# A change to a kernel

A Trainium2 kernel in raw Bass. Each change is traced through the code before it is run; then its result is given, and at the end why.

## The inputs

From the reference program:

~~~python
kernel_name = 'mk_hybrid_d1_jaxref_r8_b95f43'
~~~

The reference program's inputs, by name, type and shape:

~~~text
L0_attn_a_x: float32 [16, 256, 128]
L0_attn_a_Wq: float32 [128, 128]
L0_attn_a_Wk: float32 [128, 128]
L0_attn_a_Wv: float32 [128, 128]
L0_attn_a_Wbeta: float32 [64, 128]
L0_attn_a_bbeta: float32 [64]
L0_attn_a_Wmix: float32 [64, 128]
L0_attn_a_bmix: float32 [64]
L0_attn_a_Wout: float32 [128, 128]
L0_attn_a_bout: float32 [128]
L0_attn_a_ln_g: float32 [128]
L0_attn_a_ln_b: float32 [128]
L0_attn_b_Wq: float32 [128, 128]
L0_attn_b_bq: float32 [128]
L0_attn_b_Wk: float32 [128, 8]
L0_attn_b_bk: float32 [8]
L0_attn_b_Wv: float32 [128, 8]
L0_attn_b_bv: float32 [8]
L0_attn_b_Wo: float32 [128, 128]
L0_attn_b_bo: float32 [128]
L0_ffn_Wg: float32 [8, 128, 512]
L0_ffn_Wu: float32 [8, 128, 512]
L0_ffn_Wd: float32 [8, 512, 128]
~~~

## The kernel

This version passes the check below. Parts that the changes do not touch are left out, as marked.

~~~python
from collections import namedtuple
from contextlib import ExitStack
import numpy as np
import concourse.bass as bass
from concourse import mybir
F32 = mybir.dt.float32
F32R = mybir.dt.float32r
BF16 = mybir.dt.bfloat16
ALU = mybir.AluOpType
ACT = mybir.ActivationFunctionType
AX = mybir.AxisListType
P = 128
NSEQ, SEQ, C = 16, 256, 128
TOK = 512
SUB = TOK // P
NT = NSEQ * SEQ // TOK
SPT = TOK // SEQ
HA, DA, MA = 32, 4, 2
HB, DB = 16, 8
NE, FFN = 8, 512
# ... lines 21 to 24 left out
NG, NJ = 4, 4
RG = 32
MASKED = -1e30
UNITS = 12
# ... lines 29 to 34 stand in the diff
    eye = np.eye(P, dtype=np.float32)
    c["ident"] = eye
    pos = np.arange(SEQ, dtype=np.float32)
    inv = (1.0 / 10000.0 ** (np.arange(DA // 2, dtype=np.float32) / (DA // 2))).astype(np.float32)
    d = np.arange(P) // HA
    ang = pos[None, :] * inv[d % (DA // 2)][:, None]
# ... lines 41 to 83 left out
C_B = CPOS["cos_b"][0]
C_MASK = CPOS["mask_rows"][0]
# ... lines 86 to 113 stand in the diff
          ("stack", 1, 1): (15, 1, 2), ("sums", 0, 0): (20, 1, 2), ("sums", 0, 1): (21, 1, 2),
          ("ot", 0): (22, 1, 2), ("out", 0): (23, 1, 2), ("sums", 1, 0): (27, 1, 2), ("sums", 1, 1): (27, 2, 1),
          ("ot", 1): (28, 1, 2), ("out", 1): (29, 1, 2), "fturn": (33, 2, 2)}
# ... lines 117 to 123 left out
def side_cells():
# ... lines 125 to 134 left out
    for s in range(2 * NT):
        put(ffn_slot(s) + BACK_CELL[0], BACK_CELL[1], BACK_CELL[2], ("back", s))
    return found
CELLS, EARLIER, _seen = {}, {}, {}
for (_g, _point, _bank), _key in sorted(side_cells().items(), key=lambda x: x[0]):
    if _key not in CELLS.setdefault((_g, _point), []):
        CELLS[_g, _point].append(_key)
# ... lines 142 to 148 stand in the diff
def after(eng, sem, n):
    if n > 0:
        eng.wait_ge(sem, n)
def program(nc, a_x, a_Wq, a_Wk, a_Wv, a_Wbeta, a_bbeta, a_Wmix, a_bmix, a_Wout, a_bout, a_ln_g, a_ln_b,
            b_Wq, b_bq, b_Wk, b_bk, b_Wv, b_bv, b_Wo, b_bo, f_Wg, f_Wu, f_Wd, consts, out):
    ctx = ExitStack()
    with ctx:
        def sb(name, shape, dt=F32):
            return ctx.enter_context(nc.sbuf_tensor(name, shape, dt))
        def sem(name):
            return ctx.enter_context(nc.semaphore(name))
        def sems(prefix, names):
            return namedtuple(prefix, names)(*[sem(f"{prefix}_{n}") for n in names.split()])
        def spread(ap, n):
            return bass.AP(ap.tensor, ap.offset, [ap.ap[0], [0, n], ap.ap[1]])
        def r3(ap, n):
            return ap.rearrange("p (a b) -> p a b", a=n)
        psum = [ctx.enter_context(nc.psum_tensor(f"bank{i}", [P, 512], F32))[:, :] for i in range(4)]
        pair = ctx.enter_context(nc.psum_tensor("pair", [P, 2, 512], F32))[:, :, :]
        fbank = psum[0:3]
        dbank = psum[3]
        sbank = [pair[:, 0, :], pair[:, 1, :], ctx.enter_context(nc.psum_tensor("single", [P, 512], F32))[:, :]]
        abank = ctx.enter_context(nc.psum_tensor("abank", [P, 512], F32))[:, :]
        X = sb("X", [P, NT, SUB, C])
        CST = sb("CST", [P, C_MASK])
        def cst(name):
            at, w = CPOS[name]
# ... lines 176 to 182 left out
        GB = sb("GB", [P, 4, C])
# ... lines 184 to 186 left out
        BA = sb("BA", [P, 2, MA])
        BMIXD = sb("BMIXD", [P, 2])
        SELR = sb("SELR", [P, 2 * NJ + 4, P], F32R)
        MASKB = sb("MASKB", [P, 3, P], BF16)
        WBH = sb("WBH", [P, 4, P], F32R)
        WBL = sb("WBL", [P, 4, P], F32R)
        WVH = sb("WVH", [P, DB], F32R)
        WVL = sb("WVL", [P, DB], F32R)
        NormT = namedtuple("NormT", "ST MV VE RSTD NM NB")
        def norm_tiles(tag):
# ... lines 197 to 203 stand in the diff
        W = sb("W", [P, WRING, 2, 3, FFN], F32R)
# ... lines 205 to 211 stand in the diff
        kept_w = nc.dram_tensor("kept_w", [NE, P, 2 * 3 * FFN], F32)
        kept_sel = nc.dram_tensor("kept_sel", [P, len(SELS) * P], F32)
        arena = -(-nc.sbuf_base // 64) * 64
        at = {"now": arena}
        def take(name, *shape, dt=F32):
            t = nc.alloc_sbuf_tensor_at(name, [P, *shape], dt, offset=at["now"])
# ... lines 218 to 224 left out
        S = take("S", MA, 5, TOK)
# ... lines 226 to 230 left out
        R1 = take("R1", 2, TOK)
        R2 = take("R2", 2, TOK)
# ... lines 233 to 235 left out
        U = take("U", 2, TOK)
        EX = take("EX", 2, TOK)
        Y = here("Y", u_at, TOK)
        Z = here("Z", u_at + 4 * TOK, SUB, C)
        ZN = here("ZN", u_at + 8 * TOK, SUB, C)
        PQ = take("PQ", TOK)
        TB = take("TB", MA, TOK)
# ... lines 243 to 246 left out
        WS = take("WS", 2, 3, FFN)
# ... lines 248 to 262 left out
        KST = take("KST", TOK, dt=F32R)
# ... lines 264 to 273 left out
        b_end = at["now"]
        assert max(a_end, b_end) <= nc.sbuf_usable_end, (a_end, b_end, nc.sbuf_usable_end)
        ld = sems("ld", "x0 x1 x tables masks sel0 sel wa wb ba bb raw0 raw1")
        pr = sems("prep", "wt wtc la ones wb mask wout ba bmix bqkr bqk zero wh wl wld")
        kept = [sem(f"kept{i}") for i in range(WRING)]
# ... lines 279 to 285 stand in the diff
        F = sems("f", "gate up sil half mul hh hl hlv down ys back done")
        stored = sem("stored")
        def proj_done(t, name):
            return A.proj, len(PROJ) * t + PROJ.index(name) + 1
        def proj_read(t, name):
            if name in ROPED:
                return A.roped, 4 * t + ROPED.index(name) + 1
            if name in GATED:
                return A.gated, 3 * t + GATED.index(name) + 1
            return A.valued, DA * t + int(name[1]) + 1
# ... lines 296 to 304 left out
        def by_sub(ap):
            return ap.rearrange("p (s c) -> p s c", s=SUB)
# ... lines 307 to 326 stand in the diff
            else:
                eng.wait_ge(wfull[x % WRING], 16 * len([y for y in range(NE, x + 1) if y % WRING == x % WRING]))
        def consumed(key):
            if key[0] == "back":
                return F.done, key[1] + 1
# ... lines 332 to 371 left out
        def _(sp):
# ... lines 373 to 404 left out
            for x in range(NE, 2 * NT * NE):
# ... lines 406 to 410 left out
                sp.dma_start(w_slot(x), kept_w[x % NE]).then_inc(wfull[x % WRING], 16)
                if x % NE == 4 and x // NE > NT:
                    t = x // NE - NT - 1
                    sp.wait_ge(F.done, NT + t + 1)
                    sp.dma_start(o_tok[:, t], X[:, t, :, :]).then_inc(stored, 16)
            sp.wait_ge(F.done, 2 * NT)
            sp.dma_start(o_tok[:, NT - 1], X[:, NT - 1, :, :]).then_inc(stored, 16)
            sp.wait_ge(stored, 16 * NT)
        @block.gpsimd
        def _(g):
            def norm_rs(s, t, m):
                g.wait_ge(s.mv, SUB * (m + 1))
                after(g, s.rs, m)
                g.tensor_scalar(t.VE[:, :], t.MV[:, :, 1], LN_EPS, None, ALU.add).then_inc(s.ve, 1)
# ... lines 425 to 428 left out
                g.tensor_tensor(t.NM[:, :], t.MV[:, :, 0], t.RSTD[:, :], ALU.mult).then_inc(s.nm, 1)
                g.wait_ge(s.nm, m + 1)
                g.tensor_scalar(t.NB[:, :], t.NM[:, :], -1.0, None, ALU.mult).then_inc(s.nb, 1)
# ... lines 432 to 438 stand in the diff
                for k in ks:
# ... lines 440 to 490 stand in the diff
                    norm_rs(n_in, TIN, NT + t)
                if r == -12:
                    g.wait_ge(n_in.xn, SUB * (NT + t + 1))
                    if t == 0:
                        g.wait_ge(ld.bb, 48)
                    g.tensor_tensor(X[:, t, :, :], X[:, t, :, :], spread(GB[:, 3, :], SUB), ALU.add).then_inc(B.biased, 1)
                if r in (-6, -5):
# ... lines 498 to 504 left out
                    g.tensor_tensor(QK[:, i, :], B1[:, i, :], B2[:, i, :], ALU.add).then_inc((B.u_q, B.u_k)[i], 1)
# ... lines 506 to 517 stand in the diff
                half = DB // 2
# ... lines 519 to 521 left out
                if slot == first + 1:
                    g.tensor_copy(hd(1)[:, :, 0:half], wq[:, :, half:DB]).then_inc(pr.wb, 1)
                    g.tensor_copy(hd(1)[:, :, half:DB], wq[:, :, 0:half]).then_inc(pr.wb, 1)
                if slot == first + 2:
                    g.tensor_copy(hd(2), spread(WKB[:, :], HB)).then_inc(pr.wb, 1)
                if slot == first + 3:
                    g.tensor_copy(hd(3)[:, :, 0:half], spread(WKB[:, half:DB], HB)).then_inc(pr.wb, 1)
                    g.tensor_copy(hd(3)[:, :, half:DB], spread(WKB[:, 0:half], HB)).then_inc(pr.wb, 1)
# ... lines 530 to 533 left out
                if slot == first + 5:
                    g.wait_ge(pr.wb, 8)
                    g.tensor_tensor(WBL[:, :, :], WB[:, :, :], WBH[:, :, :].bitcast(F32),
                                    ALU.subtract).then_inc(pr.wb, 1)
                    g.tensor_tensor(WVL[:, :], WVB[:, :], WVH[:, :].bitcast(F32), ALU.subtract).then_inc(pr.wb, 1)
                if slot == first + 6:
                    g.wait_ge(ld.masks, 16)
                    for k in range(2):
                        g.tensor_copy(MASKB[:, k, :], MRAW[:, k, :]).then_inc(pr.mask, 1)
                    g.tensor_copy(MASKB[:, 2, :], ident).then_inc(pr.mask, 1)
# ... lines 544 to 547 left out
                if slot == first + 8:
                    br = lambda k: BQKR[:, k, :].rearrange("p (h d) -> p h d", d=DB)
                    bq = BRAW[:, 0:C].rearrange("p (h d) -> p h d", d=DB)
                    g.tensor_copy(BQKR[:, 0, :], BRAW[:, 0:C]).then_inc(pr.bqkr, 1)
                    g.tensor_copy(br(1)[:, :, 0:half], bq[:, :, half:DB]).then_inc(pr.bqkr, 1)
                    g.tensor_copy(br(1)[:, :, half:DB], bq[:, :, 0:half]).then_inc(pr.bqkr, 1)
# ... lines 554 to 560 stand in the diff
                    g.memset(VF[:, :, :], 0.0).then_inc(pr.zero, 1)
            g.memset(ONES[:, :], 1.0).then_inc(pr.ones, 1)
            g.memset(HALF[:, :], -0.5).then_inc(pr.ones, 1)
            g.wait_ge(ld.ba, 80)
# ... lines 565 to 571 stand in the diff
                for t, r in b_tiles(slot):
# ... lines 573 to 575 left out
        def _(act):
            def norm_apply(s, t, m, dst, src):
                act.wait_ge(s.nb, m + 1)
                for k in range(SUB):
                    act.activation(dst[:, k, :], src(k), ACT.Identity, bias=t.NB[:, k:k + 1],
                                   scale=t.RSTD[:, k:k + 1]).then_inc(s.xn, 1)
# ... lines 582 to 599 stand in the diff
                act.activation(XTH[:, s % 2, :], bank, ACT.Copy).then_inc(n_f.hi, 1)
            def in_hi(m, bank):
                act.wait_ge(n_in.tp, m + 1)
                if m < NT:
                    after(act, A.proj, len(PROJ) * m)
                else:
                    act.wait_ge(A.proj, len(PROJ) * NT)
                    after(act, B.v_ready, m - NT)
                act.activation(XH[:, :], bank, ACT.Copy).then_inc(n_in.hi, 1)
            def weights_hi(x):
                act.wait_ge((ld.raw0, ld.raw1)[x % 2], 48 * (x // 2 + 1))
                if x >= WRING:
                    act.wait_ge(F.down, FC * (x - WRING + 1))
# ... lines 613 to 655 stand in the diff
                act.wait_ge(B.t_ready, m + 1)
                if m >= PT_RING // 2:
                    act.wait_ge(B.pv, pv_of(m - PT_RING // 2))
                at = 2 * m % PT_RING
                act.activation(PT[:, at:at + 2, :], pair, ACT.Exp, scale=DB ** -0.5).then_inc(B.t_used, 1)
# ... lines 661 to 669 stand in the diff
                    i = r + 5
                    act.wait_ge((B.u_q, B.u_k)[i], t + 1)
                    after(act, B.kst_ready, t)
                    act.activation(QKH[:, i, :], QK[:, i, :], ACT.Copy).then_inc(B.hi, 1)
                for j, at in enumerate((-3, -2, -2, -1)):
                    if r == at:
                        act.wait_ge(B.st_ready, NJ * t + j + 1)
                        after(act, B.q2_ready, 4 * t)
                        act.activation(QST[:, j, :], sbank[B_CELL[f"qst{j}"][2]], ACT.Copy).then_inc(B.st_used, 1)
                if r == -1:
                    act.wait_ge(B.kst_ready, t + 1)
                    after(act, B.t_ready, 12 * t)
                    act.activation(KST[:, :], sbank[B_CELL["kst"][2]], ACT.Copy).then_inc(B.kst_used, 1)
# ... lines 683 to 707 left out
            for k in range(6):
                w = P if k in (0, 1, 2, 5) else HA * MA
                act.wait_ge(pr.wt, k + 1)
                act.activation(WT[:, k, 0:w], [*psum, *sbank][k][:, 0:w], ACT.Copy).then_inc(pr.wtc, 1)
            act.wait_ge(pr.ba, 1)
            act.activation(BA[:, :, :], abank[:, 0:2 * MA].rearrange("p (a m) -> p a m", a=2), ACT.Copy,
                           scale=0.5).then_inc(pr.ba, 1)
            act.wait_ge(pr.bmix, 2)
            for slot in range(G_FIRST, G_LAST + 1):
# ... lines 717 to 722 left out
                n = unit_of(slot - 1)
                if n is not None:
                    hidden_hi(n)
                for t, r in a_tiles(slot):
# ... lines 727 to 737 stand in the diff
                    act.wait_ge(pr.bqk, 1)
                    act.activation(BQK[:, :], abank[:, 0:4], ACT.Copy).then_inc(pr.bqk, 1)
        @block.tensor
        def _(pe):
            SQ, SL, SK, SKL, SKONE, SID = 0, 1, 2 * NJ, 2 * NJ + 1, 2 * NJ + 2, 2 * NJ + 3
# ... lines 743 to 746 left out
            def gate(n):
# ... lines 748 to 752 left out
                after(pe, F.mul, n - 1)
                w = x % WRING
                split_product(fbank[2 * n % 3], W[:, w, 0, 0, cols], W[:, w, 1, 0, cols], XTH[:, s % 2, :],
                              XTL[:, s % 2, :]).then_inc(F.gate, 1)
# ... lines 757 to 763 stand in the diff
            def down(n):
                s, x, cols = n // UNIT, n // FC, slice(n % FC * P, (n % FC + 1) * P)
                low_done(pe, n)
                if n % UNIT == 0:
                    after(pe, F.ys, s)
                w = x % WRING
                split_product(dbank, W[:, w, 0, 2, cols], W[:, w, 1, 2, cols], HH[:, n % HRING, :],
                              HL[:, n % HRING, :], start=(n % UNIT == 0),
                              stop=(n % UNIT == UNIT - 1)).then_inc(F.down, 1)
            def turn(s, m, dst, src):
                pe.wait_ge(s.xn, SUB * (m + 1))
                for k in range(SUB):
                    x = pe.transpose(dst[:, k * P:(k + 1) * P], src[:, k, :], ident)
                x.then_inc(s.tp, 1)
            def back(s, dst):
                pe.wait_ge(F.ys, s + 1)
# ... lines 780 to 802 left out
            def denominators(t, dst):
                pe.wait_ge(A.prod0, 5 * t + 1)
                pe.wait_ge(A.prod1, 5 * t + 1)
# ... lines 806 to 810 left out
                x.then_inc(A.den, 1)
            def weights(t, m, dst):
                pe.wait_ge(A.wgt, t + 1)
# ... lines 814 to 816 left out
                x.then_inc(A.rep, 1)
            def project_z(t, dst):
                pe.wait_ge(A.y, t + 1)
                for k in range(SUB):
                    cols = slice(k * P, (k + 1) * P)
                    x = pe.matmul(dst[:, cols], Y[:, cols], WOUT[:, :], start=True, stop=True)
# ... lines 823 to 829 stand in the diff
                    denominators(t, dst)
                elif name in ("rep0", "rep1"):
                    weights(t, int(name[3]), dst)
                elif name == "z":
# ... lines 834 to 836 left out
            def rows(t, b, i):
                if (b, i) == (0, 0):
                    pe.wait_ge(B.kst_used, t + 1)
                    pe.wait_ge(B.st_used, NJ * (t + 1))
# ... lines 841 to 843 left out
                ks = [KST[g * RG:(g + 1) * RG, b * SEQ:(b + 1) * SEQ] for g in groups]
# ... lines 845 to 852 left out
                else:
                    half = (units[0] - NG) % 2
# ... lines 855 to 862 left out
            def cols(t, b, i):
                n = SPT * t + b
                z, w = i // 3, i % 3
                q2 = Q2[:, b, 2 * z:2 * z + 2, :]
                if i == 0:
                    pe.wait_ge(B.q2_used, 2 * (n + 1))
                rg = lambda g: slice(g * RG, (g + 1) * RG)
                if w < 2:
# ... lines 871 to 874 left out
                    for x in range(2):
                        m = pe.matmul(r3(pair[:, x, :], 2)[:, :, 0:P], MASKB[:, 2, :], spread(MASKB[:, 1, :], 2),
                                      start=False, stop=True, skip_group_check=True)
                else:
                    key = lambda g: KST[rg(g), b * SEQ + P:(b + 1) * SEQ]
# ... lines 880 to 892 stand in the diff
                if not last:
# ... lines 894 to 905 left out
            def turn_sums(n, a, dst):
                pe.wait_ge(B.os, 2 * (n + 1))
                for j in range(NJ):
                    at = (j % 2) * SEQ + a * P
                    m = pe.transpose(dst[:, j * P:(j + 1) * P], OS[:, j // 2, at:at + P], ident)
                m.then_inc(B.turn, 1)
# ... lines 912 to 933 left out
            def project_b(t, i, dst):
                pe.wait_ge(n_in.lo, NT + t + 1)
                split_product(dst, WBH[:, i, :], WBL[:, i, :], XH[:, :], XL[:, :]).then_inc(B.proj, 1)
# ... lines 937 to 948 left out
            def key_stack(t, bk):
                pe.wait_ge(B.lo, 2 * (t + 1))
                pe.matmul(bk, SELR[:, SK, :], QKH[:, 1, :], start=True, stop=False)
                pe.matmul(bk, SELR[:, SKL, :], QKL[:, 1, :], start=False, stop=False)
# ... lines 953 to 959 stand in the diff
                    project_v(dst)
                elif name == "kst":
                    key_stack(t, dst)
                elif name == "fturn":
                    turn(n_f, NT + t, dst, XNF)
# ... lines 965 to 1040 left out
        def _(v):
            def norm_stats(s, t, m, src):
# ... lines 1043 to 1045 left out
                v.wait_ge(s.st, SUB * (m + 1))
# ... lines 1047 to 1049 left out
            def norm_lo(s, m, src, hi, lo):
                v.wait_ge(s.hi, m + 1)
                v.tensor_tensor(lo, src, hi.bitcast(F32), ALU.subtract).then_inc(s.lo, 1)
            def gated_half(n):
                gated = SG[:, n % 2, :]
                v.wait_ge(F.sil, n + 1)
                v.scalar_tensor_tensor(gated, gated, 1.0, fbank[2 * n % 3], ALU.add, ALU.mult).then_inc(F.half, 1)
# ... lines 1057 to 1073 stand in the diff
                v.tensor_tensor(x, x, by_sub(bank), ALU.add).then_inc(F.done, 1)
            def rope_part(t, k, name, table, dst):
                v.wait_ge(*proj_done(t, name))
                after(v, (A.u_k, A.u_q)[k], t)
                after(v, A.y, t)
# ... lines 1079 to 1091 stand in the diff
                                ALU.mult).then_inc(A.valued, 1)
            def scan(t, m, c):
                v.wait_ge(A.beta, t + 1)
                if c < 4:
                    v.wait_ge(*proj_read(t, f"v{c}"))
                after(v, A.den, t)
                after(v, A.num, 2 * t)
                v.tensor_tensor_scan(S[:, m, c, :], BETA[:, m, :], KV[:, c, :], 0.0, ALU.mult,
                                     ALU.add).then_inc(A.scan, 1)
            def product(t, c):
                v.wait_ge(A.scan, 10 * t + SCANS.index((0, c)) + 1)
                v.wait_ge(A.phi_q, t + 1)
                v.tensor_tensor(S[:, 0, c, :], S[:, 0, c, :], PQ[:, :], ALU.mult).then_inc(A.prod0, 1)
            def weighted(t, m):
                v.wait_ge(A.rs, 2 * t + m + 1)
                v.wait_ge(A.num, 2 * t + m + 1)
# ... lines 1108 to 1175 stand in the diff
                after(v, B.nml, 2 * (n - 1))
                v.wait_ge(B.row_ready, 6 * n + i + 1)
                k = ROW_PAIRS[i][0]
                if k < NG:
                    dst, src = NM[:, b, 0, NJ * k:NJ * (k + 2)], pair.rearrange("p x (j c) -> p (x j) c", j=NJ)
                else:
                    g, half = (k - NG) // 2, (k - NG) % 2
                    dst = r3(NM[:, b, 1, NJ * g:NJ * (g + 2)], 2)[:, :, 2 * half:2 * half + 2]
                    src = pair.rearrange("p x (j c) -> p x j c", j=2)
                v.tensor_reduce(dst, src, AX.X, ALU.max, negate=True).then_inc(B.row_used, 1)
# ... lines 1186 to 1273 left out
            for c in range(DA):
                v.tensor_copy(dh(4 + c), spread(hd(2)[:, c, :], DA)).then_inc(pr.la, 1)
            for m in range(MA):
                hm = WT[:, 3, 0:HA * MA].rearrange("p (h m) -> p m h", m=MA)
                v.tensor_copy(dh(8 + m), spread(hm[:, m, :], DA)).then_inc(pr.la, 1)
            hm = WT[:, 4, 0:HA * MA].rearrange("p (h m) -> p m h", m=MA)
            for b in range(SPT):
                dst = LA[:, 10 + b, :].rearrange("p (b m h) -> p b m h", b=SPT, m=MA)
                for m in range(MA):
                    v.tensor_tensor(dst[:, b, m, :], hm[:, m, :], hm[:, 1 - m, :], ALU.subtract).then_inc(pr.la, 1)
# ... lines 1284 to 1286 left out
            v.tensor_tensor(LAL[:, :, :], LA[:, :, :], LAH[:, :, :].bitcast(F32), ALU.subtract).then_inc(pr.la, 1)
            v.tensor_scalar(WOUT[:, :], WT[:, 5, :], 0.5, None, ALU.mult).then_inc(pr.wout, 1)
            v.wait_ge(pr.ba, 2)
            v.tensor_tensor(BMIXD[:, 0:1], BA[:, 1, 0:1], BA[:, 1, 1:2], ALU.subtract).then_inc(pr.bmix, 1)
            v.wait_ge(pr.bmix, 1)
            v.tensor_scalar(BMIXD[:, 1:2], BMIXD[:, 0:1], cst("sign"), None, ALU.mult).then_inc(pr.bmix, 1)
# ... lines 1293 to 1307 stand in the diff
                    side_a(t, r)
                for t, r in b_tiles(slot):
                    side_b(t, r)
                for s in range(2 * NT):
                    if slot == ffn_slot(s) + BACK_CELL[0]:
                        residual(s, sbank[BACK_CELL[2]])
# ... lines 1314 to 1321 stand in the diff
_INS = ["L0_attn_a_" + n for n in "x Wq Wk Wv Wbeta bbeta Wmix bmix Wout bout ln_g ln_b".split()] + \
       ["L0_attn_b_" + n for n in "Wq bq Wk bk Wv bv Wo bo".split()] + ["L0_ffn_" + n for n in "Wg Wu Wd".split()]
# ... lines 1324 to 1342 left out
~~~

## The check

Each version is built for the chip and then run in the instruction-level simulator with its race detector on. The run must end, and the outputs must be finite and agree with the reference within bounds. A version can fail by a data race, a semaphore race, a deadlock, NaN or inf, wrong values, a read of memory that it has not written, or a refusal by the build. The simulator fills memory that was never written with NaN and refuses most reads of bytes that still belong to an earlier tile.

## Change 1, to the kernel above

~~~diff
--- before.py
+++ after.py
@@ -29,6 +29,7 @@
 ROW_PAIRS = [(0, 1), (2, 3), (4, 6), (5, 7), (8, 10), (9, 11)]
 PT_RING = 8
 HRING = 4
+HFRING = 3
 WRING = 3
 def constants():
     c = {}
@@ -86,28 +87,29 @@
 C_SEL = CPOS["qhi_0"][0]
 SELS = [f"q{p}_{j}" for j in range(NJ) for p in ("hi", "lo")] + ["khi", "klo", "kone", "eye"]
 UNIT = NE * FC
-GAP = 6
-A_SHIFT = 1
+TANH = (NT - 1) * UNIT
+POOL_LOW = (0, 2, 4, 6, 8, 10, 12)
+GAP = 4
+A_SHIFT = -2
 B_LEAD = 36
-A_FIRST = -36
 LAG = 3
 def ffn_slot(s):
     return UNIT * s + (GAP if s >= NT else 0)
 def a_slot(t):
-    return ffn_slot(t - 1) + A_SHIFT if t else A_FIRST
+    return ffn_slot(t - 1) + A_SHIFT
 def b_slot(t):
     return ffn_slot(NT + t) - B_LEAD
 BQK_TILE = 4
 BQK_SLOT = a_slot(BQK_TILE) + 2
-G_FIRST = a_slot(0) - 12
+G_FIRST = a_slot(0) - 15
 G_LAST = ffn_slot(2 * NT - 1) + UNIT + LAG + 2
 def unit_of(g):
     s = g // UNIT if g < UNIT * NT else (g - GAP) // UNIT if g >= UNIT * NT + GAP else -1
     return UNIT * s + (g - ffn_slot(s)) if 0 <= s < 2 * NT else None
-A_CELL = {"turn": (-9, 2, 2), "k": (-6, 0, 0), "ks": (-6, 1, 1), "q": (-5, 0, 0), "qs": (-5, 1, 1), "b0": (-4, 0, 0),
-          "b1": (-4, 1, 1), "mx": (-3, 0, 0), "v0": (-3, 1, 1), "v1": (-2, 0, 0), "v2": (-2, 1, 1), "v3": (-1, 0, 0),
-          "den": (4, 0, 0), "rep0": (9, 0, 0), "rep1": (9, 1, 1), "z": (16, 2, 2), "fturn": (27, 2, 2)}
-NUM_POINT = ((10, 1), (14, 0))
+A_CELL = {"turn": (-12, 2, 1), "k": (-9, 1, 0), "ks": (-8, 1, 1), "b0": (-8, 2, 2), "q": (-7, 1, 0), "qs": (-6, 1, 1),
+          "b1": (-6, 2, 2), "mx": (-5, 1, 0), "v0": (1, 1, 0), "den": (3, 2, 1), "v1": (4, 1, 0), "v2": (6, 0, 0),
+          "rep0": (6, 1, 1), "rep1": (7, 1, 2), "v3": (8, 1, 0), "z": (20, 2, 2), "fturn": (31, 1, 2)}
+NUM_POINT = ((13, 1), (17, 1))
 B_CELL = {"turn": (-13, 1, 2), "q": (-8, 1, 0), "qs": (-8, 2, 1), "k": (-7, 1, 2), "ks": (-7, 2, 0), "v": (-5, 1, 0),
           "qst0": (-3, 1, 0), "qst1": (-3, 2, 1), "qst2": (-2, 1, 2), "qst3": (-2, 2, 0), "kst": (-1, 1, 1),
           ("stack", 0, 0): (8, 1, 2), ("stack", 0, 1): (9, 1, 2), ("stack", 1, 0): (14, 1, 2),
@@ -142,7 +144,7 @@
     if _seen.get(_bank) and _seen[_bank] not in EARLIER.setdefault(_key, []):
         EARLIER[_key].append(_seen[_bank])
     _seen[_bank] = _key
-PROJ = ["k", "ks", "q", "qs", "b0", "b1", "mx", "v0", "v1", "v2", "v3"]
+PROJ = ["k", "ks", "b0", "q", "qs", "b1", "mx", "v0", "v1", "v2", "v3"]
 ROPED, GATED = ["k", "ks", "q", "qs"], ["b0", "b1", "mx"]
 BPROJ = ["q", "qs", "k", "ks"]
 SCANS = [(0, 4), (1, 4), (0, 0), (0, 1), (0, 2), (0, 3), (1, 0), (1, 1), (1, 2), (1, 3)]
@@ -197,7 +199,7 @@
             return NormT(sb(f"ST_{tag}", [P, SUB, 6]), sb(f"MV_{tag}", [P, SUB, 2]),
                          *[sb(f"{n}_{tag}", [P, SUB]) for n in ("VE", "RSTD", "NM", "NB")])
         TIN, TZ, TF = norm_tiles("in"), norm_tiles("z"), norm_tiles("f")
-        XN = sb("XN", [P, SUB, C])
+        XN = sb("XN", [P, 2, SUB, C])
         XNF = sb("XNF", [P, SUB, C])
         XH = sb("XH", [P, TOK], F32R)
         XL = sb("XL", [P, TOK], F32R)
@@ -205,7 +207,7 @@
         XTH = sb("XTH", [P, 2, TOK], F32R)
         XTL = sb("XTL", [P, 2, TOK], F32R)
         SG = sb("SG", [P, 2, TOK])
-        HF = sb("HF", [P, HRING, TOK])
+        HF = sb("HF", [P, HFRING, TOK])
         HH = sb("HH", [P, HRING, TOK], F32R)
         HL = sb("HL", [P, HRING, TOK], F32R)
         YS = sb("YS", [P, TOK])
@@ -279,7 +281,7 @@
         wfull = [sem(f"wfull{i}") for i in range(WRING)]
         NORM = "st mv ve rs nm nb xn tp hi lo"
         n_in, n_z, n_f = sems("nin", NORM), sems("nz", NORM), sems("nf", NORM)
-        A = sems("a", "proj roped gated valued u_k u_q ex_k ex_q re_k re_q phi_k phi_q clip scaled beta scan prod0 prod1 num den dp rc wgt rep "
+        A = sems("a", "proj roped gated valued u_k u_q ex re phi_k phi_q clip scaled beta scan prod0 prod1 num den dp rc wgt rep "
                       "rs ay y xb z zsum zg zb done")
         B = sems("b", "proj roped half u_q u_k hi lo v_ready v_used st_ready st_used kst_ready kst_used row_ready row_used nmh nml "
                       "q2_ready q2_used t_ready t_used pv os turn ro o ot otc out biased done")
@@ -307,20 +309,18 @@
         def tiles(g, slot, lo, hi):
             return [(t, g - slot(t)) for t in range(NT) if lo <= g - slot(t) <= hi]
         def a_tiles(g):
-            return tiles(g, a_slot, -12, 30)
+            return tiles(g, a_slot, -15, 32)
         def b_tiles(g):
             return tiles(g, b_slot, -16, 35)
+        def on_pool(n):
+            return n >= NT * UNIT or n % UNIT in POOL_LOW
         def low_done(eng, n):
-            if n >= NT * UNIT:
-                eng.wait_ge(F.hl, n - NT * UNIT + 1)
-            elif n >= 0:
-                eng.wait_ge(F.hlv, n + 1)
+            if n >= 0:
+                eng.wait_ge(F.hl if on_pool(n) else F.hlv, len([m for m in range(n + 1) if on_pool(m) == on_pool(n)]))
         def split_done(eng, x):
-            if x < WRING:
-                eng.wait_ge(pr.wl, 3 * (x + 1))
-            else:
-                eng.wait_ge(pr.wl, 3 * WRING + 2 * (x - WRING + 1))
-                eng.wait_ge(pr.wld, x - WRING + 1)
+            if x > 0:
+                eng.wait_ge(pr.wl, 3 * x if x < WRING else 6 + 2 * (x - 2))
+            eng.wait_ge(pr.wld, 3 + max(0, x - 2))
         def w_ready(eng, x):
             if x < NE:
                 split_done(eng, x)
@@ -432,7 +432,7 @@
             def hidden_lo(n):
                 g.wait_ge(F.hh, n + 1)
                 after(g, F.down, n - HRING + 1)
-                g.tensor_tensor(HL[:, n % HRING, :], HF[:, n % HRING, :], HH[:, n % HRING, :].bitcast(F32),
+                g.tensor_tensor(HL[:, n % HRING, :], HF[:, n % HFRING, :], HH[:, n % HRING, :].bitcast(F32),
                                 ALU.subtract).then_inc(F.hl, 1)
             def weights_lo(x, ks):
                 g.wait_ge(pr.wh, x + 1)
@@ -440,51 +440,49 @@
                     g.tensor_tensor(W[:, x % WRING, 1, k, :], WS[:, x % 2, k, :], W[:, x % WRING, 0, k, :].bitcast(F32),
                                     ALU.subtract).then_inc(pr.wl, 1)
             def side_a(t, r):
-                if r == -11:
+                if r == -14:
                     norm_rs(n_in, TIN, t)
-                if r == 0:
+                if r == -9:
                     g.wait_ge(n_in.tp, t + 1)
-                    g.tensor_tensor(XN[:, :, :], XN[:, :, :], spread(GB[:, 2, :], SUB), ALU.add).then_inc(A.xb, 1)
-                if r in (-5, -4):
-                    k, name = (0, "k") if r == -5 else (1, "q")
-                    u = (A.u_k, A.u_q)[k]
-                    g.wait_ge(*proj_read(t, name))
+                    xn = XN[:, t % 2, :, :]
+                    g.tensor_tensor(xn, xn, spread(GB[:, 2, :], SUB), ALU.add).then_inc(A.xb, 1)
+                if r in (-6, -4):
+                    k, name = (0, "k") if r == -6 else (1, "q")
                     g.wait_ge(*proj_read(t, name + "s"))
                     after(g, (A.phi_k, A.phi_q)[k], t)
                     after(g, A.done, t)
-                    g.tensor_tensor(U[:, k, :], R1[:, k, :], R2[:, k, :], ALU.add).then_inc(u, 1)
-                if r == -2:
-                    g.wait_ge(*proj_read(t, "b0"))
+                    g.tensor_tensor(U[:, k, :], R1[:, k, :], R2[:, k, :], ALU.add).then_inc((A.u_k, A.u_q)[k], 1)
+                if r == -3:
                     g.wait_ge(*proj_read(t, "b1"))
                     g.tensor_scalar(TB[:, :, :], TB[:, :, :], 2 * BMAX - 1, 2 * BMIN - 1,
                                     ALU.min, ALU.max).then_inc(A.clip, 1)
-                if r == -1:
+                if r == -2:
                     g.wait_ge(A.clip, t + 1)
                     after(g, A.scan, 10 * t)
                     g.tensor_scalar(BETA[:, :, :], TB[:, :, :], 0.5, 0.5, ALU.mult, ALU.add).then_inc(A.scaled, 1)
                     g.wait_ge(A.scaled, t + 1)
                     g.memset(BETA[:, :, 0::SEQ], 0.0).then_inc(A.beta, 1)
-                for c, at in ((4, 2), (0, 7), (1, 10), (2, 11), (3, 12)):
+                for c, at in ((4, 2), (0, 13), (1, 14), (2, 15), (3, 16)):
                     if r == at:
                         g.wait_ge(A.scan, 10 * t + SCANS.index((1, c)) + 1)
                         g.wait_ge(A.phi_q, t + 1)
                         g.tensor_tensor(S[:, 1, c, :], S[:, 1, c, :], PQ[:, :], ALU.mult).then_inc(A.prod1, 1)
-                if r == 15:
+                if r == 19:
                     g.wait_ge(A.ay, 2 * (t + 1))
                     after(g, A.z, t)
                     g.tensor_tensor(Y[:, :], AY[:, 0, :], AY[:, 1, :], ALU.add).then_inc(A.y, 1)
-                if r == 19:
+                if r == 23:
                     norm_rs(n_z, TZ, t)
-                if r == 20:
+                if r == 24:
                     g.wait_ge(n_z.xn, SUB * (t + 1))
                     g.tensor_tensor(ZN[:, :, :], ZN[:, :, :], spread(GB[:, 0, :], SUB), ALU.mult).then_inc(A.zg, 1)
-                if r == 21:
+                if r == 25:
                     g.wait_ge(A.zg, t + 1)
                     g.tensor_tensor(ZN[:, :, :], ZN[:, :, :], spread(GB[:, 1, :], SUB), ALU.add).then_inc(A.zb, 1)
-                if r == 22:
+                if r == 26:
                     g.wait_ge(A.zb, t + 1)
                     g.tensor_tensor(X[:, t, :, :], X[:, t, :, :], ZN[:, :, :], ALU.add).then_inc(A.done, 1)
-                if r == 24:
+                if r == 29:
                     norm_rs(n_f, TF, t)
             def side_b(t, r):
                 if r == -15:
@@ -506,12 +504,10 @@
                 if r == 31:
                     norm_rs(n_f, TF, NT + t)
             def early(slot):
-                if slot in (A_FIRST - 7, A_FIRST - 3, A_FIRST + 3):
-                    weights_lo({A_FIRST - 7: 0, A_FIRST - 3: 1, A_FIRST + 3: 2}[slot], (0, 1, 2))
-                if 0 <= slot < UNIT and slot >= 7 and (slot - 7) % 4 < 2:
-                    x = WRING + (slot - 7) // 4
-                    if x < NE:
-                        weights_lo(x, ((slot - 7) % 4 * 2,))
+                if slot in (a_slot(0) + 3, a_slot(0) + 7):
+                    weights_lo(1 if slot == a_slot(0) + 3 else 2, (0, 1, 2))
+                if 8 <= slot < 8 + 4 * (NE - WRING) and slot % 4 < 2:
+                    weights_lo(WRING + (slot - 8) // 4, (slot % 4 * 2,))
                 first = 2 * UNIT
                 hd = lambda k: WB[:, k, :].rearrange("p (h d) -> p h d", d=DB)
                 wq = WQB[:, :].rearrange("p (h d) -> p h d", d=DB)
@@ -554,7 +550,7 @@
                     g.tensor_copy(br(2), spread(BRAW[:, C:], HB)).then_inc(pr.bqkr, 1)
                     g.tensor_copy(br(3)[:, :, 0:half], spread(BRAW[:, C + half:], HB)).then_inc(pr.bqkr, 1)
                     g.tensor_copy(br(3)[:, :, half:DB], spread(BRAW[:, C:C + half], HB)).then_inc(pr.bqkr, 1)
-                if slot == a_slot(NT - 1) + 2:
+                if slot == a_slot(NT - 1) + 10:
                     g.wait_ge(A.proj, len(PROJ) * NT)
                     g.memset(NMP[:, :, :, :, :].rearrange("p a b c d -> p (a b c d)").bitcast(F32),
                              0.0).then_inc(pr.zero, 1)
@@ -565,7 +561,7 @@
             g.wait_ge(pr.ones, 2)
             for slot in range(G_FIRST, G_LAST + 1):
                 n = unit_of(slot - 1)
-                if n is not None and n >= NT * UNIT:
+                if n is not None and on_pool(n):
                     hidden_lo(n)
                 for t, r in a_tiles(slot):
                     side_a(t, r)
@@ -582,18 +578,18 @@
             def gate_act(n):
                 act.wait_ge(F.gate, n + 1)
                 after(act, F.mul, n - 1)
-                if n < NT * UNIT:
+                if n < TANH:
                     act.activation(SG[:, n % 2, :], fbank[2 * n % 3], ACT.Silu).then_inc(F.sil, 1)
                 else:
                     act.activation(SG[:, n % 2, :], fbank[2 * n % 3], ACT.Tanh, scale=0.5).then_inc(F.sil, 1)
             def hidden_hi(n):
                 act.wait_ge(F.mul, n + 1)
                 after(act, F.down, n - HRING + 1)
-                act.activation(HH[:, n % HRING, :], HF[:, n % HRING, :], ACT.Copy).then_inc(F.hh, 1)
+                act.activation(HH[:, n % HRING, :], HF[:, n % HFRING, :], ACT.Copy).then_inc(F.hh, 1)
             def evacuate(s):
                 act.wait_ge(F.down, UNIT * (s + 1))
                 after(act, F.back, s)
-                act.activation(YS[:, :], dbank, ACT.Copy, scale=1.0 if s < NT else 0.5).then_inc(F.ys, 1)
+                act.activation(YS[:, :], dbank, ACT.Copy, scale=1.0 if s < NT - 1 else 0.5).then_inc(F.ys, 1)
             def ffn_hi(s, bank):
                 act.wait_ge(n_f.tp, s + 1)
                 after(act, F.up, UNIT * (s - 1))
@@ -613,43 +609,44 @@
                     act.wait_ge(kept[x % WRING], 16 * (x // WRING))
                 act.activation(W[:, x % WRING, 0, :, :], WS[:, x % 2, :, :], ACT.Copy).then_inc(pr.wh, 1)
             def side_a(t, r):
-                if r == -10:
+                if r == -13:
                     if t == 0:
                         act.wait_ge(ld.x0, 16)
-                    norm_apply(n_in, TIN, t, XN, lambda k: X[:, t, k, :])
-                if r == -8:
+                    norm_apply(n_in, TIN, t, XN[:, t % 2, :, :], lambda k: X[:, t, k, :])
+                if r == -11:
                     in_hi(t, sbank[A_CELL["turn"][2]])
+                if r in (-7, -5):
+                    m = (r + 7) // 2
+                    act.wait_ge(*proj_done(t, f"b{m}"))
+                    after(act, A.scaled, t)
+                    act.activation(TB[:, m, :], sbank[A_CELL[f"b{m}"][2]], ACT.Tanh, bias=BA[:, 0, m:m + 1],
+                                   scale=0.5).then_inc(A.gated, 1)
                 if r == -4:
-                    for k in range(2):
-                        act.wait_ge((A.u_k, A.u_q)[k], t + 1)
-                        after(act, (A.phi_k, A.phi_q)[k], t)
-                        act.activation(EX[:, k, :], U[:, k, :], ACT.Exp).then_inc((A.ex_k, A.ex_q)[k], 1)
-                    for k in range(2):
-                        act.wait_ge((A.ex_k, A.ex_q)[k], t + 1)
-                        act.activation(U[:, k, :], U[:, k, :], ACT.Relu).then_inc((A.re_k, A.re_q)[k], 1)
-                if r == -3:
-                    for m in range(MA):
-                        act.wait_ge(*proj_done(t, f"b{m}"))
-                        after(act, A.scaled, t)
-                        act.activation(TB[:, m, :], sbank[A_CELL[f"b{m}"][2]], ACT.Tanh, bias=BA[:, 0, m:m + 1],
-                                       scale=0.5).then_inc(A.gated, 1)
-                if r == -2:
                     act.wait_ge(*proj_done(t, "mx"))
                     after(act, A.wgt, t)
                     act.activation(MIX[:, :], sbank[A_CELL["mx"][2]][:, 0:SEQ], ACT.Tanh, bias=BMIXD[:, 1:2],
                                    scale=0.5).then_inc(A.gated, 1)
-                if r in (9, 10):
-                    m = r - 9
+                if r == -3:
+                    act.wait_ge(A.u_k, t + 1)
+                    act.wait_ge(A.u_q, t + 1)
+                    after(act, A.phi_k, t)
+                    after(act, A.phi_q, t)
+                    act.activation(EX[:, :, :], U[:, :, :], ACT.Exp).then_inc(A.ex, 1)
+                if r == -2:
+                    act.wait_ge(A.ex, t + 1)
+                    act.activation(U[:, :, :], U[:, :, :], ACT.Relu).then_inc(A.re, 1)
+                if r in (7, 8):
+                    m = r - 7
                     act.wait_ge(A.rep, 2 * t + m + 1)
                     after(act, A.ay, 2 * t)
                     act.activation(RS[:, m, :], sbank[A_CELL[f"rep{m}"][2]], ACT.Copy).then_inc(A.rs, 1)
-                if r == 20:
+                if r == 23:
                     after(act, A.done, t)
                     norm_apply(n_z, TZ, t, ZN, lambda k: Z[:, k, :])
-                if r == 25:
+                if r == 30:
                     after(act, n_f.tp, t)
                     norm_apply(n_f, TF, t, XNF, lambda k: X[:, t, k, :])
-                if r == 28:
+                if r == 32:
                     ffn_hi(t, sbank[A_CELL["fturn"][2]])
             def exps(n, i):
                 m = 6 * n + i
@@ -661,9 +658,9 @@
             def side_b(t, r):
                 if r == -14:
                     after(act, n_in.tp, NT + t)
-                    if t == 0:
-                        act.wait_ge(A.zsum, NT)
-                    norm_apply(n_in, TIN, NT + t, XN, lambda k: X[:, t, k, :])
+                    if t < 2:
+                        act.wait_ge(A.zsum, NT - 1 + t)
+                    norm_apply(n_in, TIN, NT + t, XN[:, t % 2, :, :], lambda k: X[:, t, k, :])
                 if r == -13:
                     in_hi(NT + t, sbank[B_CELL["turn"][2]])
                 if r in (-5, -4):
@@ -727,11 +724,11 @@
                     side_a(t, r)
                 for t, r in b_tiles(slot):
                     side_b(t, r)
-                if slot in (A_FIRST - 8, A_FIRST - 4, A_FIRST + 2):
-                    weights_hi({A_FIRST - 8: 0, A_FIRST - 4: 1, A_FIRST + 2: 2}[slot])
-                if 6 <= slot < 6 + 4 * (NE - WRING) and (slot - 6) % 4 == 0:
-                    weights_hi(WRING + (slot - 6) // 4)
-                if slot == a_slot(NT - 1) + 3:
+                if slot in (a_slot(0) - 8, a_slot(0) - 1, a_slot(0) + 3):
+                    weights_hi({-8: 0, -1: 1, 3: 2}[slot - a_slot(0)])
+                if 7 <= slot < 7 + 4 * (NE - WRING) and slot % 4 == 3:
+                    weights_hi(WRING + (slot - 7) // 4)
+                if slot == a_slot(NT - 1) + 11:
                     act.wait_ge(pr.zero, 2)
                     act.activation(VF[:, :, DB], ONES[:, 0:SUB], ACT.Copy).then_inc(pr.zero, 1)
                 if slot == BQK_SLOT + 1:
@@ -757,7 +754,7 @@
             def up(n):
                 s, x, cols = n // UNIT, n // FC, slice(n % FC * P, (n % FC + 1) * P)
                 after(pe, F.sil, n)
-                after(pe, F.half, n - NT * UNIT)
+                after(pe, F.half, n - TANH)
                 w = x % WRING
                 split_product(fbank[(2 * n + 1) % 3], W[:, w, 0, 1, cols], W[:, w, 1, 1, cols], XTH[:, s % 2, :],
                               XTL[:, s % 2, :]).then_inc(F.up, 1)
@@ -823,7 +820,7 @@
                 x.then_inc(A.z, 1)
             def a_cell(t, name, dst):
                 if name == "turn":
-                    turn(n_in, t, dst, XN)
+                    turn(n_in, t, dst, XN[:, t % 2, :, :])
                 elif name in PROJ:
                     project(t, name, dst)
                 elif name == "den":
@@ -880,13 +877,17 @@
                     for x in range(2):
                         pe.matmul(pair[:, x, 0:SEQ], key(2 * x), q2[rg(2 * x), :, P:SEQ], start=True, stop=False,
                                   skip_group_check=True).then_inc(B.half, 1)
+                    part = lambda x, i: r3(pair[:, x, i * SEQ:(i + 1) * SEQ], 2)
                     for x in range(2):
-                        pe.matmul(r3(pair[:, x, :], NJ), MASKB[:, 2, :], spread(MASKB[:, 1, :], NJ), start=False,
-                                  stop=False, skip_group_check=True)
+                        pe.matmul(part(x, 0), MASKB[:, 2, :], spread(MASKB[:, 1, :], 2), start=False, stop=False,
+                                  skip_group_check=True)
                     pe.wait_ge(B.half, 4 * n + 2 * (z + 1))
                     for x in range(2):
-                        m = pe.matmul(pair[:, x, SEQ:2 * SEQ], key(2 * x + 1), q2[rg(2 * x + 1), :, P:SEQ],
-                                      start=False, stop=True, skip_group_check=True)
+                        pe.matmul(pair[:, x, SEQ:2 * SEQ], key(2 * x + 1), q2[rg(2 * x + 1), :, P:SEQ],
+                                  start=False, stop=False, skip_group_check=True)
+                    for x in range(2):
+                        m = pe.matmul(part(x, 1), MASKB[:, 2, :], spread(MASKB[:, 1, :], 2), start=False, stop=True,
+                                      skip_group_check=True)
                 m.then_inc(B.t_ready, 1)
             def values(n, b, z, last):
                 m = 6 * n + 3 * z
@@ -953,7 +954,7 @@
                 pe.matmul(bk, SELR[0:1, SKONE, :], ONESR[:, :], start=False, stop=True).then_inc(B.kst_ready, 1)
             def b_cell(t, name, dst):
                 if name == "turn":
-                    turn(n_in, NT + t, dst, XN)
+                    turn(n_in, NT + t, dst, XN[:, t % 2, :, :])
                 elif name in BPROJ:
                     project_b(t, BPROJ.index(name), dst)
                 elif name == "v":
@@ -1057,17 +1058,17 @@
             def hidden_lo(n):
                 v.wait_ge(F.hh, n + 1)
                 after(v, F.down, n - HRING + 1)
-                v.tensor_tensor(HL[:, n % HRING, :], HF[:, n % HRING, :], HH[:, n % HRING, :].bitcast(F32),
+                v.tensor_tensor(HL[:, n % HRING, :], HF[:, n % HFRING, :], HH[:, n % HRING, :].bitcast(F32),
                                 ALU.subtract).then_inc(F.hlv, 1)
             def hidden(n):
-                low_done(v, n - HRING)
+                low_done(v, n - HFRING)
                 gated = SG[:, n % 2, :]
-                if n >= NT * UNIT:
-                    v.wait_ge(F.half, n - NT * UNIT + 1)
+                if n >= TANH:
+                    v.wait_ge(F.half, n - TANH + 1)
                 else:
                     v.wait_ge(F.sil, n + 1)
                 v.wait_ge(F.up, n + 1)
-                v.tensor_tensor(HF[:, n % HRING, :], gated, fbank[(2 * n + 1) % 3], ALU.mult).then_inc(F.mul, 1)
+                v.tensor_tensor(HF[:, n % HFRING, :], gated, fbank[(2 * n + 1) % 3], ALU.mult).then_inc(F.mul, 1)
             def residual(s, bank):
                 v.wait_ge(F.back, s + 1)
                 x = X[:, s % NT, :, :]
@@ -1079,13 +1080,14 @@
                 v.tensor_tensor(seqs(dst), seqs(sbank[A_CELL[name][2]]), spread(cst(table), SPT),
                                 ALU.mult).then_inc(A.roped, 1)
             def phi(t, k):
-                v.wait_ge((A.re_k, A.re_q)[k], t + 1)
+                v.wait_ge(A.re, t + 1)
                 if k == 1:
                     after(v, A.prod0, 5 * t)
                     after(v, A.prod1, 5 * t)
                 v.scalar_tensor_tensor(KV[:, 4, :] if k == 0 else PQ[:, :], EX[:, k, :], 1.0, U[:, k, :],
                                        ALU.min, ALU.add).then_inc((A.phi_k, A.phi_q)[k], 1)
             def keyed(t, c):
+                after(v, A.scan, 10 * t)
                 v.wait_ge(A.phi_k, t + 1)
                 v.wait_ge(*proj_done(t, f"v{c}"))
                 v.tensor_tensor(KV[:, c, :], KV[:, 4, :], sbank[A_CELL[f"v{c}"][2]],
@@ -1108,68 +1110,64 @@
                 after(v, A.y, t)
                 v.tensor_tensor(AY[:, m, :], RS[:, m, :], abank, ALU.mult).then_inc(A.ay, 1)
             def side_a(t, r):
-                if r == -12:
+                if r == -15:
                     if t < 2:
                         v.wait_ge((ld.x0, ld.x1)[t], 16)
                     else:
                         v.wait_ge(ld.x, 16 * (NT - 2))
                     norm_stats(n_in, TIN, t, lambda i: X[:, t, i, :])
+                if r == -11:
+                    norm_lo(n_in, t, sbank[A_CELL["turn"][2]], XH[:, :], XL[:, :])
                 if r == -8:
-                    norm_lo(n_in, t, sbank[A_CELL["turn"][2]], XH[:, :], XL[:, :])
+                    rope_part(t, 0, "k", "cos_a", R1[:, 0, :])
+                if r == -7:
+                    rope_part(t, 0, "ks", "sin_a", R2[:, 0, :])
                 if r == -6:
-                    rope_part(t, 0, "k", "cos_a", R1[:, 0, :])
-                    rope_part(t, 0, "ks", "sin_a", R2[:, 0, :])
+                    rope_part(t, 1, "q", "cos_a", R1[:, 1, :])
                 if r == -5:
-                    rope_part(t, 1, "q", "cos_a", R1[:, 1, :])
                     rope_part(t, 1, "qs", "sin_a", R2[:, 1, :])
-                if r == -3:
+                if r == -1:
                     after(v, A.scan, 10 * t)
                     phi(t, 0)
-                if r == -2:
-                    keyed(t, 0)
                     phi(t, 1)
-                    keyed(t, 1)
-                if r == -1:
-                    keyed(t, 2)
-                if r == 0:
-                    keyed(t, 3)
-                for c, at in ((4, 1), (0, 3), (1, 5), (2, 8), (3, 9)):
-                    if r == at and c == 4:
-                        scan(t, 1, 4)
+                for c, at in enumerate((2, 5, 7, 9)):
+                    if r == at:
+                        keyed(t, c)
+                for c, at in ((4, 2), (0, 9), (1, 11), (2, 11), (3, 12)):
                     if r == at:
                         product(t, c)
-                for (m, c), at in zip(SCANS, (0, None, 2, 3, 4, 5, 6, 9, 10, 11)):
+                for (m, c), at in zip(SCANS, (0, 1, 3, 6, 8, 10, 12, 13, 14, 15)):
                     if r == at:
                         scan(t, m, c)
-                if r == 6:
+                if r == 4:
                     v.wait_ge(A.den, t + 1)
                     v.tensor_scalar(DP[:, :], sbank[A_CELL["den"][2]][:, 0:SEQ], DEN_EPS, None,
                                     ALU.add).then_inc(A.dp, 1)
-                if r == 7:
                     v.wait_ge(A.dp, t + 1)
                     v.reciprocal(RC[:, :], DP[:, :]).then_inc(A.rc, 1)
-                if r == 8:
+                if r == 5:
                     v.wait_ge(A.rc, t + 1)
                     v.wait_ge(*proj_read(t, "mx"))
                     after(v, A.rep, 2 * t)
                     v.scalar_tensor_tensor(WGT[:, :], MIX[:, :], 1.0, RC[:, :], ALU.add,
                                            ALU.mult).then_inc(A.wgt, 1)
-                if r == 11:
+                if r == 16:
                     weighted(t, 0)
-                if r == 14:
+                if r == 18:
                     weighted(t, 1)
-                if r == 17:
+                if r == 21:
                     v.wait_ge(A.z, t + 1)
                     v.wait_ge(A.xb, t + 1)
                     after(v, n_z.xn, SUB * t)
-                    v.tensor_tensor(Z[:, :, :], XN[:, :, :], by_sub(sbank[A_CELL["z"][2]]), ALU.add).then_inc(A.zsum, 1)
-                if r == 18:
+                    v.tensor_tensor(Z[:, :, :], XN[:, t % 2, :, :], by_sub(sbank[A_CELL["z"][2]]),
+                                    ALU.add).then_inc(A.zsum, 1)
+                if r == 22:
                     v.wait_ge(A.zsum, t + 1)
                     norm_stats(n_z, TZ, t, lambda i: Z[:, i, :])
-                if r == 23:
+                if r == 28:
                     v.wait_ge(A.done, t + 1)
                     norm_stats(n_f, TF, t, lambda i: X[:, t, i, :])
-                if r == 28:
+                if r == 32:
                     norm_lo(n_f, t, sbank[A_CELL["fturn"][2]], XTH[:, t % 2, :], XTL[:, t % 2, :])
             def maxima(t, b, i):
                 n = SPT * t + b
@@ -1293,15 +1291,15 @@
             v.wait_ge(pr.la, 19)
             for slot in range(G_FIRST, G_LAST + 1):
                 n = unit_of(slot)
-                if n is not None and n >= NT * UNIT:
+                if n is not None and n >= TANH:
                     gated_half(n)
                 for t, r in b_tiles(slot):
                     for b in range(SPT):
                         if r in ROWS_AT[b]:
                             maxima(t, b, ROWS_AT[b].index(r))
-                before = unit_of(slot - 2)
-                if before is not None and before < NT * UNIT:
-                    hidden_lo(before)
+                old = unit_of(slot - 2)
+                if old is not None and not on_pool(old):
+                    hidden_lo(old)
                 if n is not None:
                     hidden(n)
                 for t, r in a_tiles(slot):
@@ -1314,8 +1312,13 @@
                 if slot == b_slot(0) - 17:
                     v.wait_ge(pr.bqk, 2)
                     v.wait_ge(pr.zero, 3)
-                if 7 <= slot < 7 + 4 * (NE - WRING) and (slot - 7) % 4 == 0:
-                    x = WRING + (slot - 7) // 4
+                if slot == a_slot(0) - 4:
+                    v.wait_ge(pr.wh, 1)
+                    for k in range(3):
+                        v.tensor_tensor(W[:, 0, 1, k, :], WS[:, 0, k, :], W[:, 0, 0, k, :].bitcast(F32),
+                                        ALU.subtract).then_inc(pr.wld, 1)
+                if 8 <= slot < 8 + 4 * (NE - WRING) and slot % 4 == 0:
+                    x = WRING + (slot - 8) // 4
                     v.wait_ge(pr.wh, x + 1)
                     v.tensor_tensor(W[:, x % WRING, 1, 1, :], WS[:, x % 2, 1, :], W[:, x % WRING, 0, 1, :].bitcast(F32),
                                     ALU.subtract).then_inc(pr.wld, 1)
~~~

### Trace

1. Hunks in order.
 - Constants: HFRING=3; TANH=(NT-1)*UNIT; POOL_LOW; GAP 4; A_SHIFT -2; new A_CELL, NUM_POINT, PROJ order.
 - Tiles: XN doubled; HF cut from 4 to 3 slots. Semaphores: ex/re replace ex_k, ex_q, re_k, re_q.
 - Helpers: a_tiles range, on_pool, low_done, split_done.
 - Pool: HF index, side_a times, early weights, zero slot, low-part selection.
 - Scalar: Silu/Tanh boundary, HF index, evacuate scale, side_a order, XN parity, weights slots.
 - Tensor: up's half wait, XN parity, mask matmuls in cols.
 - Vector: HF ring, phi, keyed, side_a times, gated_half boundary, low parts, W slot 0 low part.

2. Numbers. FC=4, UNIT=32, NT=8, TANH=224. a_slot(t)=32t-34, so tile 0 is at -34 and tile 7 at 190; G_FIRST=-49, where r=-15 of tile 0 falls. ffn_slot(8)=260, b_slot(0)=224. Space: XN grows by 2048 bytes and HF shrinks by 2048, so the total of these two is unchanged.

3. Does HF with three slots lose data? hidden(n) does `low_done(v, n - HFRING)`; the low part waits F.hh of its own unit, so both readers of HF[n-3] are finished. low_done(5) on the Vector side: units 1, 3, 5 give hlv>=3; low_done(4): 0, 2, 4 give hl>=3. Vector issues hidden_lo(n-2) before hidden(n), so n-3 was issued a slot earlier. At n=256 and later only Pool increments hl. This closes.

4. Tanh boundary. Unit 224 is Tanh with scale 0.5, gated_half runs from 224, and hidden waits F.half n-223. up(n) writes fbank[(2n+1)%3], the bank of gate(n-1), and waits F.half n-224, which counts half(n-1). evacuate scales s=7 by 0.5. All consistent.

5. Weights. split_done: x=0 asks wld>=3; x=1 wl>=3; x=2 wl>=6; x=3 wl>=8 and wld>=4; x=7 wl>=16 and wld>=8. Vector issues three wld at slot -38 after wh 1 (Scalar slot -42). Pool gives 3 wl at -31 and 3 at -27, then k=0 and k=2 at slots 8, 9, ..., 24, 25. Scalar weights_hi runs at 7, 11, ..., 23; x=3 waits F.down 4, and LAG=3 puts down(3) at slot 6. The counts match. The sync engine's loads are left out.

6. XN parity. Tile t applies at r=-13 into XN[t%2]; the last reader is zsum(t-2). Vector waits A.zsum at r=22 of t-2 before it issues stats(t), and Scalar's nb wait descends from those stats. B tile 0 waits zsum>=7 (tile 6, half 0), and B tile 1 waits 8. From B tile 2 on, n_in.tp covers it. This closes.

7. Projection order. Cells run k -9, ks -8, b0 -8 (point 2), q -7, qs -6, b1 -6, mx -5, v0 1, v1 4, v2 6, v3 8, the same as PROJ. Readers: roped k, ks, q, qs at -8..-5; gated b0, b1, mx at -7, -5, -4. in_hi(m) waits proj 11m, so XH holds until v3, and NMP's memset waits proj 88 at slot 200 against v3 of tile 7 at 198. Closed.

8. U, EX and their aliases. Y is U[:,0], Z is U[:,1], ZN is EX[:,0]. Pool's U write for t+1 waits A.done t+1, issued just before it at the same slot (r=26 of t is r=-6 of t+1, tile t first). EX waits u_k and u_q, Relu waits A.ex, phi waits A.re. Closed.

9. Now phi and the first scans. Vector at r=-1: `after(v, A.scan, 10 * t)`, `phi(t, 0)`, `phi(t, 1)`. phi(t,0) writes KV[:, 4, :] and increments phi_k. At r=0: `scan(t, 0, 4)`, which reads KV[:, c, :] with c=4. Who orders the read behind the write? scan's waits are `v.wait_ge(A.beta, t + 1)`, then `if c < 4:` a valued wait (skipped), then A.den t and A.num 2t. None is phi_k. The wait on phi_k stands in keyed, now first called at r=2. In the code before, keyed(t,0) ran at r=-2 between phi(t,0) at -3 and scan at 0, so its `v.wait_ge(A.phi_k, t + 1)` covered the scan as well. The move removed that cover.

10. Could another wait supply the order? For t=0 the write is at slot -35 and the scan at -34. There is no FFN unit (unit_of gives None), no b tile, no other a tile, and the Vector weight split is at -38. The beta wait is met by Pool, whose chain is clip, gated b1, scaled: nothing there follows phi. phi(0,1) waits A.re only, which Scalar raised before phi. den and num are skipped at t=0. So phi_k is observed by nobody before the scan.

11. Is queue order enough? The Trainium skill's VectorE page says that the drain does not make a same-engine read-after-write safe and that the compiler treats it as needing a semaphore. It also measured that one intervening Vector op removed the stale read, and phi(t,1) does stand between. That is an observation on silicon, not an ordering by semaphore. The kernel itself waits on own-engine results everywhere else: product on A.scan, reciprocal on A.dp, hidden on F.half. scan(1,4) at r=1 has the wait missing too, though on its own A.scan nothing is asked either.

12. Remaining schedule. Scans at 0,1,3,6,8,10,12..15; keyed 2,5,7,9 each precede their scans; products at 9,11,11,12 follow scans at 3,6,8,10; Pool's at 13..16 follow 12..15. Numerator 0 at 13 follows product 12, weighted(0) is at 16, numerator 1 at 17, weighted(1) at 18. No cycle is seen.

13. Masks in cols. The even-key matmul with start=True clears the bank's bits and writes columns 0:256; the mask adds there. The odd-key matmul with start=False overwrites 256:512, whose bits are clear, and the last mask adds. Same sums as before.

14. Weighing. Values in program order would be right, so wrong numbers are not the forecast, and no wait lacks its increment among the printed lines. The one fault is the scan of KV[:, 4, :] at r=0 of tile 0, with no wait on A.phi_k after phi(t,0). It holds on every schedule, and a race detector that asks for semaphore order within an engine should report it first.

Verdict before the run: it fails with a data race (chance of passing: 8 in 100).

### Result

The version failed with a data race.

~~~text
RaceCondition: Single-core race (core 0)
READ(KV_52) without proper synchronization with prior op WRITE(KV_52) which is DVE instruction #40, but this READ is only synchronized with DVE instructions through #36.
Prior Instruction I-17125 : DVE TensorScalarPtr wait:S[a_re]>=1 out=[dt.float32@KV_52_set+2048:[[2560, 128], [1, 512]]] in=[dt.float32@EX_61_set:[[1024, 128], [1, 512]], 1, dt.float32@U_60_set:[[1024, 128], [1, 512]]] op0=AluOpType.min reverse0=False op1=AluOpType.add reverse1=False apply_transpose=False is_tensor_scalar_addr=False is_scalar_tensor_tensor=True is_tensor_tensor_scan=False negate_second_output=False  update:S[a_phi_k]++1
Current Instruction I-17129 : DVE TensorScalarPtr wait:S[a_beta]>=1 out=[dt.float32@S_51_set+2048:[[5120, 128], [1, 512]]] in=[dt.float32@BETA_67_set:[[1024, 128], [1, 512]], 0, dt.float32@KV_52_set+2048:[[2560, 128], [1, 512]]] op0=AluOpType.mult reverse0=False op1=AluOpType.add reverse1=False apply_transpose=False is_tensor_scalar_addr=False is_scalar_tensor_tensor=True is_tensor_tensor_scan=True negate_second_output=False  update:S[a_scan]++1
~~~

## Trying a fix

Step 9 found this fault. The write is phi(0,0) on KV[:, 4, :], offset 2048, Vector instruction #40, raising a_phi_k; the read is scan(0,0,4), which waits a_beta>=1 and is synchronized only through #36. Both c=4 scans need A.phi_k.

~~~diff
--- before.py
+++ after.py
@@ -1097,4 +1097,6 @@
                 if c < 4:
                     v.wait_ge(*proj_read(t, f"v{c}"))
+                else:
+                    v.wait_ge(A.phi_k, t + 1)
                 after(v, A.den, t)
                 after(v, A.num, 2 * t)
~~~

Both scans of KV[:, 4, :] now wait for phi_k t+1, which phi(t,0) raises at r=-1, before either scan is issued, so no deadlock arises and no space is used. Later increments of phi_k come from Vector after the wait. The first run stopped at slot -34, so a second fault in the shifted schedule, the three HF slots or the left-out sync loads may still show; that is the main risk. Chance of passing: 68 in 100.

The patched version passed the check.

The run confirms that the wait on `A.phi_k` in `scan` closes the reported race, and that no second fault of the schedule shows in the simulator; the patched version was not run on a chip. The patch cures the fault and gives up no part of the change. The wait before `scan(t, 1, 4)` repeats one that Vector has already passed before `scan(t, 0, 4)`, so no other place needs mending.

## Why change 1 failed

The rule behind the message is that a same-engine read on Vector needs a wait or an explicit drain behind the write. Before the change, the `v.wait_ge(A.phi_k, t + 1)` in `keyed(t, 0)` stood between phi and both scans of c=4.

Whether a chip would suffer is unclear: `phi(t, 1)` stands between the pair, and the Trainium skill's VectorE page measured that one intervening Vector instruction removed the stale read, without giving that as a guarantee.

The trace in hindsight. The forecast was right, and by the right cause. Step 9 decided it, and step 10 rightly excluded every other wait at slots -35 and -34.

Step 11 is false in "The kernel itself waits on own-engine results everywhere else": `scan(t, 1, 4)` at r == 1 reads the same `KV[:, 4, :]` with no such wait, as that step itself goes on to say. For the same reason step 14's "The one fault" leaves out that second unordered read. The patched version has neither gap.

The doubt whether the intervening `phi(t, 1)` would satisfy the checker is settled: it does not. What silicon does stays open. The pass of the patched version also supports the closings of steps 3 to 8, 12 and 13 in the simulator. Step 5 left the sync engine's weight loads unread.

To carry over. When a rescheduling moves an instruction that carried a semaphore wait on a result, its own engine's results included, list the other readers of that result and check that each still comes behind some wait for it.
